# Cross-attention, routed expert feed-forward, second cross-attention and cyclic coupling over tokens

A Trainium2 kernel in raw Bass, and a series of changes to it. Each change is traced through the code, then its result is given.

The kernel runs as one block with an instruction stream per engine, and the streams are ordered only by named semaphores that count up through both layers. Each attention layer goes over token tiles in steps of four `g` values: PE computes scores and transposes, act the exponentials, pool the normalisation, and the DVE the maxima, copies out of PSUM and residual sums. Between the layers tokens are routed to experts in slots, and pool gathers the expert rows back two per token for the DVE's `mix` calls, which overlap layer 1. A final coupling stage runs `CYCLES` rounds over four blocks of four tiles, where the DVE forms coefficients, pool most of the twist, and PE and act a small network. PSUM is one tensor of eight banks, `banks`, which the phases share by position.

## The inputs

The reference program's inputs, by name, type and shape:

~~~text
x: float32 [2, 1024, 256]
ctx_768: float32 [2, 154, 192]
g_xattn: float32 [2]
g_ffn: float32 [2]
L0_xattn_Wq: float32 [256, 1024]
L0_xattn_Wk: float32 [192, 1024]
L0_xattn_Wv: float32 [192, 1024]
L0_xattn_Wo: float32 [1024, 256]
L0_xattn_bo: float32 [256]
L0_ffn_W1: float32 [8, 256, 1024]
L0_ffn_b1: float32 [8, 1024]
L0_ffn_W2: float32 [8, 512, 256]
L0_ffn_b2: float32 [8, 256]
L0_ffn_Wr: float32 [256, 8]
L0_ffn_br: float32 [8]
L1_xattn_Wq: float32 [256, 1024]
L1_xattn_Wk: float32 [192, 1024]
L1_xattn_Wv: float32 [192, 1024]
L1_xattn_Wout: float32 [1024, 256]
L1_xattn_bout: float32 [256]
L1_ffn_cn_w1: float32 [256, 256]
L1_ffn_cn_b1: float32 [256]
L1_ffn_cn_w2: float32 [256, 128]
L1_ffn_cn_b2: float32 [128]
L1_ffn_cn_w3: float32 [128, 64]
L1_ffn_cn_b3: float32 [64]
L1_ffn_cn_w4: float32 [64, 1]
L1_ffn_cn_b4: float32 [1]
L1_ffn_gc_w1: float32 [256, 128]
L1_ffn_gc_b1: float32 [128]
L1_ffn_gc_w2: float32 [128, 64]
L1_ffn_gc_b2: float32 [64]
L1_ffn_gc_w3: float32 [64, 1]
L1_ffn_gc_b3: float32 [1]
L1_ffn_adaptive_range: float32 [1]
~~~

## The kernel

This version passes the check below. Parts that the changes do not touch are left out, as marked.

~~~python
from contextlib import ExitStack
import numpy as np
import concourse.bass as bass
from concourse import mybir
F32 = mybir.dt.float32
U32 = mybir.dt.uint32
ALU = mybir.AluOpType
ACT = mybir.ActivationFunctionType
AX = mybir.AxisListType
P = 128
EPS = 1e-5
class Attention:
    def __init__(self, index, heads_per_step, keys, remainder_width, scale, bodies):
        self.index = index
        self.hs = heads_per_step
        self.dh = 256 // heads_per_step
        self.keys = keys
        self.rw = remainder_width
        self.chunks = 4 // heads_per_step
        self.rem = keys - 128 * self.chunks
        self.width = 128 * self.chunks + remainder_width
        self.scale = scale
# ... lines 23 to 25 left out
def flamingo(nc, t_in, out):
    B, S, D = t_in["x"].shape
    T = B * S
    NT = T // P
    DK = D // P
    _, NKEY, DC = t_in["ctx_768"].shape
    CK = DC // 2
    KEYS = B * NKEY
    INNER = t_in["L0_xattn_Wq"].shape[1]
    NC = INNER // P
    E, _, H2 = t_in["L0_ffn_W1"].shape
    H = H2 // 2
    HK = H // P
# ... lines 39 to 44 left out
    STEPS = 4 * NT
    TOP = 2
    SLOTS = (TOP * T + E * (P - 1)) // P
    assert SLOTS % 2 == 1
    with ExitStack() as ctx:
        def sb(name, shape, dt=F32):
            return ctx.enter_context(nc.sbuf_tensor(name, shape, dt))
        sems = {}
        def sem(name):
            if name not in sems:
                sems[name] = ctx.enter_context(nc.semaphore(name))
            return sems[name]
        banks = ctx.enter_context(nc.psum_tensor("banks", [P, 8, 512], F32))
# ... lines 58 to 73 left out
        BLK = 4 * P
        NB = T // BLK
        CYCLES = 3
# ... lines 77 to 91 left out
        V = reg_a.part(2 * NC * 3 * P, "p (b c i n) -> p b c i n", b=2, c=NC, i=3)
# ... lines 93 to 190 left out
        xn_rows = nc.dram_tensor("xn_rows", [T, D], F32, kind="Internal").ap()
        y_slots = nc.dram_tensor("y_slots", [SLOTS * P, D], F32, kind="Internal").ap()
# ... lines 193 to 204 left out
        block = ctx.enter_context(nc.Block())
        def finals(eng, *names_counts):
            for name, count in names_counts:
                eng.wait_ge(sem(name), count)
        def load_keys_values(eng, layer):
            for w, dst, name in (("Wk", Wk, "wk_in"), ("Wv", Wv, "wv_in")):
                src = t_in[f"L{layer}_xattn_{w}"].rearrange("(k p) n -> p k n", p=CK)
                eng.dma_start(dst, src).then_inc(sem(name), 16)
        def load_attention(eng, layer):
            n = f"L{layer}_xattn_"
            eng.dma_start(Wq[:], t_in[n + "Wq"].rearrange("(k p) n -> p k n", p=P)).then_inc(sem("wq_in"), 16)
            wo, bo = ("Wo", "bo") if layer == 0 else ("Wout", "bout")
            eng.dma_start(Wo[:], t_in[n + wo].rearrange("(k p) n -> p k n", p=P)).then_inc(sem("wo_in"), 16)
            eng.dma_start(gated_bo[:], t_in[n + bo].partition_broadcast(P)).then_inc(sem("bo_in"), 16)
        def kv_units(L):
            units = [("k", c, 0) for c in range(NC)]
# ... lines 221 to 228 left out
        def kv_bank(n):
            return banks[:, n % 4] if n < NC else banks[:, 4 + (n - NC) % 3]
        def pe_kv(pe, L, kinds):
            base = KV0 * L.index
            pe.wait_ge(sem("wk_in"), 16 * (L.index + 1))
            for n, (kind, a, half) in enumerate(kv_units(L)):
# ... lines 235 to 239 left out
                if n >= (4 if n < NC else NC + 3):
                    pe.wait_ge(sem("kv_sb"), base + n - (3 if n < NC else 2))
                bank = kv_bank(n)
                for k in range(2):
                    if kind == "k":
                        o, l, r = bank[:, 0:KEYS], Wk[:, k, a * P:(a + 1) * P], ctxT[:, k, :]
                    else:
                        r = Wv[:, k, half * 512:(half + 1) * 512]
                        start = a * (NKEY if L.index == 0 else P)
                        l = ctxT[:, k, start:start + P] if kind == "v" else (
                            ctx_rem[:, k, a, :] if L.index == 0 else ctx_rem1[:, k, :])
                        o = bank
                    mm = pe.matmul(o, l, r, start=(k == 0), stop=(k == 1))
                mm.then_inc(sem("kv_ps"), 1)
        def dve_kv(dve, L, kinds, halves=range(NC)):
            base = KV0 * L.index
            for n, (kind, a, half) in enumerate(kv_units(L)):
                if kind not in kinds or a not in halves:
                    continue
                dve.wait_ge(sem("kv_ps"), base + n + 1)
                bank = kv_bank(n)
                if kind == "k" and L.index == 0:
                    for i in range(2):
                        rows = slice(64 * i, 64 * i + 64)
                        last = dve.tensor_scalar_mul(K0[rows, :, a, i * NKEY:(i + 1) * NKEY],
                                                     bank[rows, 0:KEYS].rearrange("p (b n) -> p b n", b=2), L.scale)
                elif kind == "k":
                    last = dve.tensor_scalar(K1[:, a, 0:KEYS], bank[:, 0:KEYS], L.scale, 0.0, ALU.mult, ALU.add,
                                             accum_out=kmean[:, a:a + 1])
                elif kind == "v" and L.index == 0:
                    for i in range(2):
                        last = dve.tensor_copy(
                            V[:, a, half * 4:half * 4 + 4, i, i * 64:(i + 1) * 64],
                            bank.rearrange("p (c i n) -> p c i n", c=4, i=2)[:, :, i, :])
                elif kind == "v":
                    last = dve.tensor_copy(V[:, 0, half * 4:half * 4 + 4, a, :],
                                           bank.rearrange("p (c n) -> p c n", c=4))
                else:
                    for j in range(L.hs):
                        rows = slice(L.rw * j, L.rw * (j + 1))
                        blk = (2 * j) // L.hs
                        col = (j * L.dh) % P
                        for g in range(2):
                            last = dve.tensor_copy(
                                V[rows, a, half * 4 + 2 * g + blk, 2, col:col + L.dh],
                                bank[rows, (g * L.hs + j) * L.dh:(g * L.hs + j + 1) * L.dh])
                last.then_inc(sem("kv_sb"), 1)
        def bodies(eng, L, emit):
            for first, end, peeled, before, batch, after in L.bodies:
                if peeled:
# ... lines 290 to 293 left out
        def pe_scores(pe, L, s, g, r, b):
            for u in range(2):
                K = K0[:, b, 2 * g + u, :] if L.index == 0 else K1[:, 2 * g + u, :]
                mm = pe.matmul(scores[:, g % 2, u, 0:L.score_cols], q[:, r, 2 * g + u, :], K, start=True, stop=True)
            mm.then_inc(sem("s_ps"), 1)
        def pe_transpose_x(pe, src):
            for k in range(DK):
                mm = pe.transpose(misc_ps[:, k * P:(k + 1) * P], src[:, k * P:(k + 1) * P], ident[:])
            mm.then_inc(sem("xt_ps"), 1)
        def pe_q(pe, r, half):
            for c in range(4):
                for k in range(DK):
# ... lines 306 to 323 left out
        def pe_attention(pe, L):
# ... lines 325 to 332 left out
            pe_q(pe, 0, 1)
            pe.wait_ge(sem("kv_sb"), KV0 * L.index + NC)
            if L.index == 1:
                pe.wait_ge(sem("kmean_done"), 1)
# ... lines 337 to 402 left out
            pe_out(pe, 1)
        def stats_of(dve, t, which, slot=None):
            into = stats[:, t, :] if slot is None else loop_stats[:, slot, :]
            dve.bn_stats(into, tile_of(x, t)).then_inc(sem(f"stats_{which}"), 1)
        def aggregate(dve, t, which, count, signal=True, slot=None):
            if count is not None:
                dve.wait_ge(sem(f"stats_{which}"), count)
            into = mean_var[:, t] if slot is None else moments[:, slot]
            a = dve.bn_aggr(into, stats[:, t, :] if slot is None else loop_stats[:, slot, :])
            if signal:
                a.then_inc(sem(f"var_{which}"), 1)
        def pool_rstd(pool, t, n, which, count, slot=None):
            at = slice(t, t + n) if isinstance(t, int) else bass.ds(t, n)
            source = mean_var[:, at] if slot is None else moments[:, slot:slot + 1]
            pool.wait_ge(sem(f"var_{which}"), count)
            pool.tensor_tensor(mean_var[:, at], source, zero_eps[:, :].unsqueeze(1).broadcast_to([P, n, 2]), ALU.add)\
                .then_inc(sem(f"shift_{which}"), 1)
            pool.wait_ge(sem(f"shift_{which}"), count)
            pool.tensor_tensor(rstd[:, at], mean_var[:, at, 1], minus_half[:, 0:n], ALU.pow)\
                .then_inc(sem(f"rstd_{which}"), 1)
        OUT = NT - 1
# ... lines 424 to 429 left out
        def dve_normalize(dve, t):
            dve.tensor_scalar(xn[:], tile_of(x, t), column_of(mean_var[:, :, 0], t), column_of(rstd, t),
                              ALU.subtract, ALU.mult).then_inc(sem("xn_ready"), 1)
        def mix(dve, t, r, c):
            if c == 0:
                dve.wait_ge(sem(f"gathered{r}"), 32 * (t // 2 + 1) if isinstance(t, int) else (t - r) * 16 + 32)
            else:
                dve.wait_ge(sem("mixed_first"), t + 1)
            w = weight[:, 2 + c, :]
            dve.scalar_tensor_tensor(tile_of(x, t), y_pair[:, r, c, :], column_of(w, t), tile_of(x, t),
                                     ALU.mult, ALU.add).then_inc(sem("mixed" if c else "mixed_first"), 1)
        def dve_attention(dve, L):
            t0, s0 = NT * L.index, STEPS * L.index
            if L.index == 0:
                dve.wait_ge(sem("x_first"), 16)
                for t in range(4):
                    stats_of(dve, t, "in")
                for t in range(4):
                    aggregate(dve, t, "in", 4, t == 3)
                dve.wait_ge(sem("kv_zero"), 1)
            else:
                dve.wait_ge(sem("kv_zero"), 2)
            dve_kv(dve, L, "k")
            def mixed_pair(t):
                for n in (t, t + 1):
                    for c in range(TOP):
                        mix(dve, n, n % 2, c)
                for n in (t, t + 1):
                    dve.wait_ge(sem("mixed"), n + 1)
                    stats_of(dve, n, "in")
                for n in (t, t + 1):
                    aggregate(dve, n, "in", NT + t + 2, n == t + 1)
            if L.index == 1:
                dve_kv(dve, L, "v", (0,))
                mixed_pair(0)
                dve_kv(dve, L, "v", (1,))
            if L.index == 1:
                dve.wait_ge(sem("kv_sb"), KV0 + NC)
                dve.tensor_scalar_mul(K1[:, :, KEYS], kmean[:, :], -1.0 / (3 * KEYS)).then_inc(sem("kmean_done"), 1)
            dve.wait_ge(sem("rstd_in"), 1 if L.index == 0 else 3)
            dve_normalize(dve, 0)
            dve.wait_ge(sem("xt_ps"), t0 + 1)
            dve_normalize(dve, 1)
            if L.index == 1:
                mixed_pair(2)
            if L.index == 0:
                dve.wait_ge(sem("x_rest"), 16)
                for t in range(4, NT):
                    stats_of(dve, t, "in")
                for t in range(4, NT):
                    aggregate(dve, t, "in", NT, t == NT - 1)
            def row_max(g, s):
                dve.wait_ge(sem("s_ps"), s0 + s + 1)
                if L.index == 0:
                    dve.tensor_reduce(negmax[:, g % 2, :].rearrange("p (u i) -> p u i", u=2),
                                      scores[:, g % 2, :, 0:KEYS].rearrange("p u (i n) -> p u i n", i=2),
                                      AX.X, ALU.max, negate=True).then_inc(sem("bias_ready"), 1)
                    return
                m = scores[:, g % 2, :, KEYS]
                dve.tensor_reduce(negmax[:, g % 2, 0:2], scores[:, g % 2, :, 0:KEYS], AX.X, ALU.max,
                                  negate=True).then_inc(sem("negmax_done"), 1)
                dve.wait_ge(sem("negmax_done"), s + 1)
                dve.tensor_tensor(shifted[:, g % 2, 0:2], negmax[:, g % 2, 0:2], m,
                                  ALU.subtract).then_inc(sem("shifted_done"), 1)
                dve.wait_ge(sem("shifted_done"), s + 1)
                dve.tensor_tensor(bias1[:, g % 2, 0:2], shifted[:, g % 2, 0:2], m, ALU.add).then_inc(sem("bias_ready"), 1)
            row_max(0, 0)
            dve_kv(dve, L, "vr" if L.index == 0 else "r")
            if L.index == 0:
                dve.wait_ge(sem("rstd_in"), 2)
            def evacuate_probsT(s, parity):
                dve.wait_ge(sem("pt_ps"), s0 + s + 1)
                dve.tensor_copy(probsT[:, parity, 0:512], probsT_ps[:, 0:512]).then_inc(sem("pt_sb_dve"), 1)
            def evacuate_o(s, g, r):
                dve.wait_ge(sem("o_ps"), s0 + s + 1)
                dve.tensor_copy(oT[:, r, 2 * g:2 * g + 2, :],
                                o_ps[:, 0:2 * P].rearrange("p (u n) -> p u n", u=2)).then_inc(sem("o_sb"), 1)
            def add_y(t, r):
                dve.wait_ge(sem("y_ps"), t0 + t + 1)
                dve.wait_ge(sem("xb_ready"), t0 + t + 1)
                dve.scalar_tensor_tensor(tile_of(x, t), misc_ps[:, 0:D], gates[:, L.index:L.index + 1],
                                         x_biased[:, r, :], ALU.mult, ALU.add).then_inc(sem("y_done"), 1)
            def emit(i, first, last, before, batch, after):
                for r in range(2):
                    t = 2 * i + r
                    t_first, t_last = first and r == 0, last and r == 1
                    for g in range(4):
                        s = 4 * t + g
                        mixing = L.index == 1 and (not isinstance(t, int) or t + 4 < NT)
                        if g == 0 and not first:
                            dve.wait_ge(sem("y_done"), t0 + t - 1)
                        if g == 2 and not first:
                            dve.wait_ge(sem("stats_out"), t0 + t - 1)
                        if g == 2 and mixing:
                            dve.wait_ge(sem("mixed"), t + 5)
                        if g == 3 and mixing:
                            dve.wait_ge(sem("stats_in"), NT + 1 + t + 4)
                        dve.wait_ge(sem("p_exp"), s0 + s + 1)
                        dve.reciprocal(recip[:, g % 2, 0:L.hs], sums[:, g % 2, 0:L.hs]).then_inc(sem("recip_ready"), 1)
                        if not (t_last and g == 3):
                            row_max((g + 1) % 4, s + 1)
                        if not (t_first and g == 0):
                            evacuate_probsT(s - 1, (g - 1) % 2)
                        if not (t_first and g < 2):
                            evacuate_o(s - 2, (g - 2) % 4, r if g >= 2 else 1 - r)
                        if g == 0 and not first:
                            stats_of(dve, t - 2, "out", slot=r)
                        if g == 0 and mixing:
                            mix(dve, t + 4, r, 0)
                        if g == 1 and not last:
                            dve.wait_ge(sem("xt_ps"), t0 + t + 2)
                            if L.index == 1:
                                dve.wait_ge(sem("rstd_in"), max(4, t + 3) if isinstance(t, int) else t + 3)
                            dve_normalize(dve, t + 2)
                        if g == 1 and mixing:
                            mix(dve, t + 4, r, 1)
                        if g == 2 and not first:
                            aggregate(dve, t - 2, "out", None, slot=r)
                        if g == 2 and mixing:
                            stats_of(dve, t + 4, "in", slot=2 + r)
                        if g == 3 and not t_first:
                            add_y(t - 1, 1 - r)
                        if L.index == 1 and isinstance(t, int) and t >= NT - 5 and g < 3:
                            early = 3 * (t - (NT - 5)) + g
                            if early <= t - 3:
                                dve.wait_ge(sem("rstd_out"), OUT + early + 1)
                                first_cur(dve, early)
                        if g == 3 and mixing:
                            aggregate(dve, t + 4, "in", None, slot=2 + r)
# ... lines 559 to 568 left out
        def act_attention(act, L):
# ... lines 570 to 573 left out
            def evacuate_probsT(s, parity):
                act.wait_ge(sem("pt_ps"), s0 + s + 1)
                act.copy(probsT[:, parity, 512:640], probsT_ps[:, 512:640]).then_inc(sem("pt_sb_act"), 1)
            def evacuate_q(t, r, half):
                act.wait_ge(sem("q_ps"), 2 * (t0 + t) + half + 1)
                act.copy(q[:, r, 4 * half:4 * half + 4, :],
                         misc_ps.rearrange("p (c n) -> p c n", c=4)).then_inc(sem("q_sb"), 1)
# ... lines 581 to 594 left out
            def emit(i, first, last, before, batch, after):
                for r in range(2):
                    t = 2 * i + r
                    t_first, t_last = first and r == 0, last and r == 1
                    for g in range(4):
                        s = 4 * t + g
                        if not (t_last and g == 3):
                            if not (t_first and g == 0):
                                act.wait_ge(sem("p_norm"), s0 + s)
                            exponentials((g + 1) % 4, s + 1)
                        if not (t_first and g == 0):
                            evacuate_probsT(s - 1, (g - 1) % 2)
                        if not t_last:
                            if g == 0:
                                evacuate_xT(t + 1, 1 - r)
                            if g == 1:
                                evacuate_q(t + 1, 1 - r, 0)
                            if g == 2:
                                evacuate_q(t + 1, 1 - r, 1)
            bodies(act, L, emit)
            evacuate_probsT(STEPS - 1, 1)
        def slots_now(pool, t, r, reused):
            if isinstance(t, int):
                now = slot[:, :, t]
            else:
                now = slot[:, :, bass.ds(t, 1)].rearrange("p c a -> p (c a)")
            if reused is not None:
                pool.wait_ge(sem("mixed"), reused if not isinstance(reused, int) else t - 1)
            pool.tensor_copy(slot_now[:, r, :], now).then_inc(sem("slot_now_ready"), 1)
        def gather(pool, t, r):
# ... lines 625 to 628 left out
        def pool_attention(pool, L):
            t0, s0 = NT * L.index, STEPS * L.index
            def emit(i, first, last, before, batch, after):
                for r in range(2):
                    t = 2 * i + r
                    for g in range(4):
                        s = 4 * t + g
                        pool.wait_ge(sem("recip_ready"), s0 + s + 1)
                        gathering = L.index == 1 and (not isinstance(t, int) or t + 5 < NT)
                        if g == 1 and gathering:
                            pool.wait_ge(sem("slot_now_ready"), t + 6)
                        if not (first and r == 0 and g < 2):
                            pool.wait_ge(sem("pt_ps"), s0 + s - 1)
                        pr = probs[:, g % 2, :].rearrange("p (j n) -> p j n", j=L.hs)
                        whole = normed[:, g % 2, 0:512].rearrange("p (j n) -> p j n", j=L.hs)
                        rest = normed[:, g % 2, 512:640].rearrange("p (j n) -> p j n", j=L.hs)
                        rc = recip[:, g % 2, 0:L.hs].unsqueeze(2)
                        split = L.chunks * P
                        pool.tensor_tensor(whole, pr[:, :, 0:split], rc.broadcast_to([P, L.hs, split]), ALU.mult)
                        pool.tensor_tensor(rest, pr[:, :, split:L.width], rc.broadcast_to([P, L.hs, L.rw]),
                                           ALU.mult).then_inc(sem("p_norm"), 1)
                        if L.index == 1 and g == 0 and (not isinstance(t, int) or 1 <= t <= NT - 4):
                            pool_rstd(pool, t + 3, 1, "in", t + 4, slot=3 - r)
                        if g == 0 and gathering:
                            slots_now(pool, t + 5, 1 - r, t + 4)
                        if g == 1 and gathering:
                            gather(pool, t + 5, 1 - r)
                        if g == 3 and not first:
                            pool_rstd(pool, t - 2, 1, "out", OUT * L.index + t - 1, slot=r)
                        if g == 2:
                            pool.wait_ge(sem("xn_ready"), t0 + t + 1)
                            if not first:
                                pool.wait_ge(sem("y_done"), t0 + t - 1)
                            pool.tensor_tensor(x_biased[:, r, :], tile_of(x, t), gated_bo[:],
                                               ALU.add).then_inc(sem("xb_ready"), 1)
            if L.index == 0:
                pool.wait_ge(sem("eps_ready"), 1)
                pool_rstd(pool, 0, 4, "in", 1)
                pool.wait_ge(sem("gates_ready"), 1)
                pool.wait_ge(sem("bo_in"), 16)
                pool.tensor_tensor(gated_bo[:], gated_bo[:], gates[:, 0:1].broadcast_to([P, D]), ALU.mult)\
                    .then_inc(sem("gbo_ready"), 1)
                pool_rstd(pool, 4, NT - 4, "in", 2)
                pool.wait_ge(sem("gbo_ready"), 1)
            else:
                pool.wait_ge(sem("bo_in"), 32)
                pool.tensor_tensor(gated_bo[:], gated_bo[:], gates[:, 1:2].broadcast_to([P, D]), ALU.mult)\
                    .then_inc(sem("gbo_ready"), 1)
                pool_rstd(pool, 2, 2, "in", 4)
                pool.wait_ge(sem("gbo_ready"), 2)
            bodies(pool, L, emit)
            pool_rstd(pool, NT - 2, 2, "out", OUT * (L.index + 1))
        def pe_routing(pe):
            pe.wait_ge(sem("wr_in"), 32)
            pe.wait_ge(sem("y_done"), NT)
            for n in range(NT + 3):
                if n < NT:
                    pe.wait_ge(sem("xe_ready"), n + 1)
                    if n >= 4:
# ... lines 688 to 709 left out
        def dve_routing(dve):
# ... lines 711 to 716 left out
            for t in range(NT):
                dve.tensor_scalar(xn_all[:, t, :], x[:, t, :], mean_var[:, t, 0:1], rstd[:, t:t + 1],
                                  ALU.subtract, ALU.mult).then_inc(sem("xe_ready"), 1)
            dve.wait_ge(sem("logit_ps"), NT)
            link(dve.tensor_tensor(logits[:], misc_ps[:, 0:NT * E].rearrange("p (t e) -> p t e", t=NT),
# ... lines 722 to 733 left out
            link(last)
            dve.tensor_tensor(either[:], chosen[:, 0], chosen[:, 1], ALU.add).then_inc(sem("either_ready"), 1)
            dve.wait_ge(sem("rank_ps"), 1)
            link(dve.tensor_copy(totals[:], banks[:, 5, 0:NT * E].rearrange("p (t e) -> p t e", t=NT)))
# ... lines 738 to 746 left out
            link(dve.tensor_reduce(owner_f[:], owner_cmp, AX.X, ALU.add))
            dve.tensor_scalar(owner[:], owner_f[:], float(E - 1), None, ALU.min).then_inc(sem("owner_ready"), 1)
            link(dve.tensor_tensor(tiles_base[:], tiles_end[:], tiles_of[:], ALU.subtract))
            link(dve.tensor_tensor(place_i[:], upto[:], totals[:], ALU.subtract))
# ... lines 751 to 776 left out
            link(dve.tensor_scalar_mul(weight[:, 2, :], weight[:, 0, :], gates[:, 2:3]))
            dve.tensor_tensor(weight[:, 3, :], weight[:, 1, :], weight[:, 2, :], ALU.mult).then_inc(sem("weight_ready"), 1)
        def act_routing(act):
            for t in range(NT):
# ... lines 781 to 785 left out
            act.activation(weight[:, 1, :], weight[:, 0, :], ACT.Exp).then_inc(sem("margin_exp"), 1)
        def slot_bodies(eng, emit):
            emit(0)
            with eng.Fori(1, SLOTS // 2 - 1) as i:
# ... lines 790 to 804 left out
            def emit(i):
                first = isinstance(i, int) and i == 0
                for j, r in body_tiles(i):
                    sp.wait_ge(sem("ey_sb"), j + 1)
                    sp.dma_start(tile_of(ys, j), y_slot[:, r]).then_inc(sem(f"ey_out{r}"), 16)
# ... lines 810 to 831 left out
            def emit(i):
                first = isinstance(i, int) and i == 0
                for j, r in body_tiles(i):
                    final = not is_tile(j + 1)
                    if not final:
                        e_next = owner_of(pe, j + 1)
                        pe.wait_ge(sem("xgt_sb"), j + 2)
                        if not (first and r == 0):
                            pe.wait_ge(sem("a_read"), j)
                        hidden(e_next, 1 - r, 0)
                    pe.wait_ge(sem("act_ready"), j + 1)
                    if not first:
                        pe.wait_ge(sem("at_sb"), j - 1)
                    for k in range(HK):
                        mm = pe.transpose(banks[:, 4 + r, k * P:(k + 1) * P], a_act[:, r, k * P:(k + 1) * P], ident[:])
                    mm.then_inc(sem("at_ps"), 1)
                    if not final:
                        if not (first and r == 0):
                            pe.wait_ge(sem("g_read"), j)
                        hidden(e_next, 1 - r, 1)
                    if is_tile(j + 2):
                        turn_x(j + 2, i + 1, r)
                    e = owner_of(pe, j)
                    pe.wait_ge(sem("at_sb"), j + 1)
                    if not (first and r == 0):
                        pe.wait_ge(sem("ey_sb"), j)
                    for k in range(HK):
                        w = W2[:, bass.ds(e, 1), k, :].rearrange("p a n -> p (a n)")
                        mm = pe.matmul(o_ps[:, 0:D], actT[:, r, k, :], w, start=(k == 0), stop=(k == HK - 1))
                    mm.then_inc(sem("ey_ps"), 1)
# ... lines 862 to 872 left out
            def emit(i):
                first = isinstance(i, int) and i == 0
                for j, r in body_tiles(i):
                    act.wait_ge(sem("at_ps"), j + 1)
                    if not first:
                        act.wait_ge(sem("ey_ps"), j - 1)
                    act.copy(actT[:, r], banks[:, 4 + r, :].rearrange("p (k n) -> p k n", k=HK)).then_inc(sem("at_sb"), 1)
                    if is_tile(j + 1):
                        silu(j + 1, 1 - r)
                    if is_tile(j + 2):
                        evacuate_x(j + 2, r)
# ... lines 884 to 900 left out
            def emit(i):
                first = isinstance(i, int) and i == 0
                for j, r in body_tiles(i):
                    if is_tile(j + 1):
                        inputs(j + 1, 1 - r, not (first and r == 0))
                    e = owner_of(dve, j)
                    dve.wait_ge(sem("ey_ps"), j + 1)
                    if not first:
                        dve.wait_ge(sem(f"ey_out{r}"), 16 * i)
                    dve.tensor_tensor(y_slot[:, r], o_ps[:, 0:D], b2[:, bass.ds(e, 1), :].rearrange("p a n -> p (a n)"),
                                      ALU.add).then_inc(sem("ey_sb"), 1)
# ... lines 912 to 928 left out
            def emit(i):
                first = isinstance(i, int) and i == 0
                for j, r in body_tiles(i):
                    if is_tile(j + 2):
                        pool.wait_ge(sem("xgt_ps"), j + 1)
                        pool.wait_ge(sem("token_now_ready"), j + 3)
                    pool.wait_ge(sem("silu_done"), j + 1)
                    pool.wait_ge(sem("g_read"), j + 1)
                    pool.tensor_tensor(a_act[:, r, :], a_act[:, r, :], g_act[:, r, :], ALU.mult).then_inc(sem("act_ready"), 1)
                    if is_tile(j + 2):
                        gather_x(r)
                    if is_tile(j + 3):
                        pool.wait_ge(sem(f"xg_in{1 - r}"), 16 * (i + 1 + r))
                        tokens_now(j + 3, 1 - r)
# ... lines 943 to 960 left out
        LOADS = 16
        ORDER = [("turn", 0), ("turn", 1), ("l1", 0), ("turn", 2), ("l1", 1), ("turn", 3), ("l2", 0), ("l1", 2),
                 ("l2", 1), ("l3", 0), ("l1", 3), ("l2", 2), ("l3", 1), ("l4", 0), ("l2", 3), ("l3", 2), ("l4", 1),
                 ("l3", 3), ("l4", 2), ("l4", 3)]
        def cycles(eng, emit):
            emit(0)
            with eng.Fori(1, CYCLES - 1) as c:
                emit(c)
            emit(CYCLES - 1)
        def is_first(c):
            return isinstance(c, int) and c == 0
        def is_last(c):
            return isinstance(c, int) and c == CYCLES - 1
        def pe_coupling(pe):
            def stage(kind, j, c):
                if kind == "turn":
                    if is_first(c):
                        pe.wait_ge(sem("cur_first"), 4 * j + 4)
                    else:
                        pe.wait_ge(sem("cur_ready"), NB * (c - 1) + j + 1)
                    for k in range(DK):
                        for t in range(4):
# ... lines 983 to 1020 left out
            def emit(c):
                for kind, j in ORDER:
                    if is_first(c) and (kind, j) in AFTER:
                        global_layer(AFTER.index((kind, j)))
                    if is_first(c) and (kind, j) == ("l1", NB - 1):
                        pe.wait_ge(sem("g_sb"), 3)
                    stage(kind, j, c)
            cycles(pe, emit)
        AFTER = [("l1", 2), ("l2", 1), ("l3", 0)]
        def act_coupling(act):
# ... lines 1031 to 1033 left out
            def global_layer(n):
# ... lines 1035 to 1037 left out
                if n < 2:
                    act.activation(dst, src, ACT.Gelu, bias=bias).then_inc(sem("g_sb"), 1)
                else:
                    act.activation(dst, src, ACT.Tanh, bias=bias, scale=0.5).then_inc(sem("g_sb"), 1)
            def stage(kind, j, c):
                if kind == "turn":
# ... lines 1044 to 1059 left out
                elif kind == "l3":
                    act.wait_ge(sem("l3_ps"), NB * c + j + 1)
                    act.activation(h3T[0:64, j, :], banks[0:64, 2 * j + 1, :], ACT.Gelu, bias=cb3).then_inc(sem("l3_sb"), 1)
                else:
                    act.wait_ge(sem("l4_ps"), NB * c + j + 1)
                    act.activation(tf[:, 4 * j:4 * j + 4], banks[:, 2 * j, 0:4], ACT.Tanh, bias=half_b4,
                                   scale=0.5).then_inc(sem("tf_ready"), 1)
            def emit(c):
                for kind, j in ORDER:
                    if is_first(c) and (kind, j) in AFTER:
                        global_layer(AFTER.index((kind, j)))
                    stage(kind, j, c)
            cycles(act, emit)
        def first_cur(dve, t):
            dve.tensor_scalar(tile_of(cur, t), tile_of(x, t), column_of(mean_var[:, :, 0], t), column_of(rstd, t),
                              ALU.subtract, ALU.mult).then_inc(sem("cur_first"), 1)
        def dve_coupling(dve):
            dve.wait_ge(sem("rstd_out"), 2 * OUT)
            for t in (NT - 3, NT - 2, NT - 1):
# ... lines 1079 to 1083 left out
            dve.tensor_scalar_mul(slope[:, 1:2], reach, -0.3)
            dve.tensor_copy(gw3_wide, gw3.broadcast_to([64, P])).then_inc(sem("gw3_wide_ready"), 1)
            dve.wait_ge(sem("turn_sb"), NB)
            sums_of = block_sum.rearrange("p k (b j) -> p k b j", b=B)
            dve.tensor_reduce(mean_sum, sums_of, AX.X, ALU.add).then_inc(sem("level_step"), 1)
            dve.wait_ge(sem("level_step"), 1)
            dve.tensor_scalar_mul(mean_sb, mean_sum, 1.0 / S).then_inc(sem("mean_sb"), 1)
            dve.wait_ge(sem("g_sb"), 3)
            dve.tensor_scalar(level_part, g3, reach, 0.7, ALU.mult, ALU.mult).then_inc(sem("level_step"), 1)
            dve.wait_ge(sem("level_step"), 2)
            dve.tensor_scalar(level[:, 0, :], level_part, 1.0, 0.1, ALU.mult, ALU.add)
            dve.tensor_scalar(level[:, 1, :], level_part, -1.0, -0.1, ALU.mult, ALU.add).then_inc(sem("level_step"), 1)
            dve.wait_ge(sem("level_step"), 3)
            def coefficients(j, c):
                b = j // (NB // B)
                tiles = slice(4 * j, 4 * j + 4)
                dve.wait_ge(sem("tf_ready"), NB * c + j + 1)
                t2 = tf[:, tiles].unsqueeze(2).broadcast_to([P, 4, 2])
                dve.tensor_scalar(coef[:, tiles, 0:4:3], t2, slope[:, 0:1], level[:, 0, b:b + 1], ALU.mult, ALU.add)
                dve.tensor_scalar(coef[:, tiles, 1:3], t2, slope[:, 1:2], level[:, 1, b:b + 1], ALU.mult, ALU.add)\
                    .then_inc(sem("coef_ready"), 1)
            def twisted(j):
                return twist[:, 4 * j:4 * j + 4, :]
            def update(j, c):
                tiles = slice(4 * j, 4 * j + 4)
                dve.wait_ge(sem("twist_ready"), NB * c + j + 1)
                dve.tensor_tensor(cur[:, tiles, :], cur[:, tiles, :], twisted(j), ALU.add)\
                    .then_inc(sem("cur_ready"), 1)
            def gain(j, source, name):
                tiles = slice(4 * j, 4 * j + 4)
                dve.scalar_tensor_tensor(x[:, tiles, :], source, gates[:, 3:4], x[:, tiles, :],
                                         ALU.mult, ALU.add).then_inc(sem(name), 1)
            def last_twist(j):
                dve.wait_ge(sem("coef_ready"), NB * (CYCLES - 1) + j + 1)
                twist_half(dve, j, 1).then_inc(sem("half_twisted"), 1)
                dve.wait_ge(sem("half_twisted"), j + 1)
                dve.wait_ge(sem("twist_ready"), NB * (CYCLES - 1) + j + 1)
                dve.wait_ge(sem("x_partial"), j + 1)
                gain(j, twisted(j), "x_final")
            def emit(c):
                if is_last(c):
                    for j in range(NB):
                        dve.wait_ge(sem("cur_ready"), NB * (c - 1) + j + 1)
                        gain(j, cur[:, 4 * j:4 * j + 4, :], "x_partial")
                    for j in range(NB):
                        coefficients(j, c)
                        last_twist(j)
                    return
                coefficients(0, c)
                coefficients(1, c)
                update(0, c)
                coefficients(2, c)
                coefficients(3, c)
                for j in range(1, NB):
                    update(j, c)
            cycles(dve, emit)
        def twist_half(eng, j, h):
            tiles = slice(4 * j, 4 * j + 4)
            src = slice(128, 256) if h == 0 else slice(0, 128)
            return eng.tensor_tensor(
                twist[:, tiles, h * 128:(h + 1) * 128].rearrange("p t (s n) -> p t s n", s=2),
                cur[:, tiles, src].rearrange("p t (s n) -> p t s n", s=2),
                coef[:, tiles, 2 * h:2 * h + 2].unsqueeze(3).broadcast_to([P, 4, 2, 64]), ALU.mult)
        def pool_coupling(pool):
            def emit(c):
                for j in range(NB):
                    pool.wait_ge(sem("coef_ready"), NB * c + j + 1)
                    half = twist_half(pool, j, 0)
                    if not is_last(c):
                        half = twist_half(pool, j, 1)
                    half.then_inc(sem("twist_ready"), 1)
            cycles(pool, emit)
        @block.sync
        def _(sp):
            xs = t_in["x"].rearrange("b s d -> (b s) d").rearrange("(t p) d -> p t d", p=P)
            c2 = t_in["ctx_768"].rearrange("b s d -> (b s) d")
            sp.dma_start(ctx_rows[:, 0:2], c2[0:256].rearrange("(r p) d -> p r d", p=P)).then_inc(sem("ctx_in"), 16)
            sp.dma_start(ctx_rows[0:KEYS - 256, 2], c2[256:KEYS]).then_inc(sem("ctx_in"), 16)
            sp.dma_start(x[:, 0:4], xs[:, 0:4]).then_inc(sem("x_first"), 16)
            load_keys_values(sp, 0)
            for name, g in (("g_xattn", 0), ("g_ffn", 2)):
                sp.dma_start(gates[:, g:g + 2], t_in[name].partition_broadcast(P)).then_inc(sem("gates_in"), 16)
            load_attention(sp, 0)
            sp.dma_start(x[:, 4:NT], xs[:, 4:NT]).then_inc(sem("x_rest"), 16)
# ... lines 1168 to 1172 left out
            sp.dma_start(b1[:], t_in["L0_ffn_b1"].rearrange("e n -> (e n)").partition_broadcast(P)
                         .rearrange("p (e n) -> p e n", e=E)).then_inc(sem("b12_in"), 16)
            sp.dma_start(b2[:], t_in["L0_ffn_b2"].rearrange("e n -> (e n)").partition_broadcast(P)
                         .rearrange("p (e n) -> p e n", e=E)).then_inc(sem("b12_in"), 16)
            sp.dma_start(W2[:], t_in["L0_ffn_W2"].rearrange("e (k p) n -> p e k n", p=P)).then_inc(sem("w2_in"), 16)
            sp_experts(sp)
            for r in range(2):
                sp.wait_ge(sem(f"ey_out{r}"), 16 * ((SLOTS + 1 - r) // 2))
            load_attention(sp, 1)
            sp.wait_ge(sem("mixed"), 4)
            load_coupling(sp)
            outs = out.rearrange("b s d -> (b s) d").rearrange("(t p) d -> p t d", p=P)
            for j in range(NB):
                sp.wait_ge(sem("x_final"), j + 1)
                sp.dma_start(outs[:, 4 * j:4 * j + 4], x[:, 4 * j:4 * j + 4]).then_inc(sem("stored"), 16)
            sp.wait_ge(sem("stored"), 16 * NB)
        @block.gpsimd
        def _(pool):
            pool.memset(ident[:], 0.0).then_inc(sem("ident_zero"), 1)
# ... lines 1192 to 1211 left out
            pool.memset(V, 0.0).then_inc(sem("kv_zero"), 1)
            pool.memset(probs, 0.0).then_inc(sem("pads_zero"), 1)
            pool_attention(pool, L0)
            pool_experts(pool)
            pool.wait_ge(sem("ey_sb"), SLOTS)
            pool.memset(V[:, 0, :, 2, :], 0.0).then_inc(sem("kv_zero"), 1)
            for r in range(2):
                pool.wait_ge(sem(f"ey_out{r}"), 16 * ((SLOTS + 1 - r) // 2))
            for t in range(5):
                if t == 2:
                    pool_rstd(pool, 0, 2, "in", 3)
                slots_now(pool, t, t % 2, None if t < 2 else t - 1)
                pool.wait_ge(sem("slot_now_ready"), t + 1)
                gather(pool, t, t % 2)
                if t == 1:
                    pool.memset(probs, 0.0).then_inc(sem("pads_zero"), 1)
            pool_attention(pool, L1)
            pool_coupling(pool)
        @block.scalar
        def _(act):
            act.wait_ge(sem("gates_in"), 32)
            act.activation(gates[:], gates[:], ACT.Tanh).then_inc(sem("gates_ready"), 1)
            act_attention(act, L0)
            act_routing(act)
# ... lines 1236 to 1275 left out
_INS = ["x", "ctx_768", "g_xattn", "g_ffn"] + [f"L0_xattn_{n}" for n in ("Wq", "Wk", "Wv", "Wo", "bo")] \
# ... lines 1277 to 1280 left out
def kernel(**inputs):
# ... lines 1282 to 1285 left out
    for name in _INS:
        a = np.ascontiguousarray(inputs[name])
        arrays[f"in_{name}"] = a
        aps[name] = nc.dram_tensor(f"in_{name}", a.shape, mybir.dt.from_np(a.dtype), kind="ExternalInput").ap()
    shape = arrays["in_x"].shape
    out = nc.dram_tensor("out", shape, F32, kind="ExternalOutput").ap()
# ... lines 1292 to 1295 left out
~~~

## The check

Each version is built for the chip and then run in the instruction-level simulator with its race detector on. The run must end, and the outputs must be finite and agree with the reference within bounds. A version can fail by a data race (a PSUM bank conflict among them), a semaphore race, a deadlock, NaN or inf, wrong values, a read of memory that it has not written, or a refusal by the build. The simulator fills memory that was never written with NaN and refuses most reads of bytes that still belong to an earlier tile.

## Change 1, to the kernel above

~~~diff
--- before.py
+++ after.py
@@ -1066,7 +1066,7 @@
                                    scale=0.5).then_inc(sem("tf_ready"), 1)
             def emit(c):
                 for kind, j in ORDER:
-                    if is_first(c) and (kind, j) in AFTER:
+                    if isinstance(c, int) and (kind, j) in AFTER:
                         global_layer(AFTER.index((kind, j)))
                     stage(kind, j, c)
             cycles(act, emit)
@@ -1102,33 +1102,12 @@
                 dve.tensor_scalar(coef[:, tiles, 0:4:3], t2, slope[:, 0:1], level[:, 0, b:b + 1], ALU.mult, ALU.add)
                 dve.tensor_scalar(coef[:, tiles, 1:3], t2, slope[:, 1:2], level[:, 1, b:b + 1], ALU.mult, ALU.add)\
                     .then_inc(sem("coef_ready"), 1)
-            def twisted(j):
-                return twist[:, 4 * j:4 * j + 4, :]
             def update(j, c):
                 tiles = slice(4 * j, 4 * j + 4)
                 dve.wait_ge(sem("twist_ready"), NB * c + j + 1)
-                dve.tensor_tensor(cur[:, tiles, :], cur[:, tiles, :], twisted(j), ALU.add)\
+                dve.tensor_tensor(cur[:, tiles, :], cur[:, tiles, :], twist[:, tiles, :], ALU.add)\
                     .then_inc(sem("cur_ready"), 1)
-            def gain(j, source, name):
-                tiles = slice(4 * j, 4 * j + 4)
-                dve.scalar_tensor_tensor(x[:, tiles, :], source, gates[:, 3:4], x[:, tiles, :],
-                                         ALU.mult, ALU.add).then_inc(sem(name), 1)
-            def last_twist(j):
-                dve.wait_ge(sem("coef_ready"), NB * (CYCLES - 1) + j + 1)
-                twist_half(dve, j, 1).then_inc(sem("half_twisted"), 1)
-                dve.wait_ge(sem("half_twisted"), j + 1)
-                dve.wait_ge(sem("twist_ready"), NB * (CYCLES - 1) + j + 1)
-                dve.wait_ge(sem("x_partial"), j + 1)
-                gain(j, twisted(j), "x_final")
             def emit(c):
-                if is_last(c):
-                    for j in range(NB):
-                        dve.wait_ge(sem("cur_ready"), NB * (c - 1) + j + 1)
-                        gain(j, cur[:, 4 * j:4 * j + 4, :], "x_partial")
-                    for j in range(NB):
-                        coefficients(j, c)
-                        last_twist(j)
-                    return
                 coefficients(0, c)
                 coefficients(1, c)
                 update(0, c)
@@ -1137,22 +1116,23 @@
                 for j in range(1, NB):
                     update(j, c)
             cycles(dve, emit)
-        def twist_half(eng, j, h):
-            tiles = slice(4 * j, 4 * j + 4)
-            src = slice(128, 256) if h == 0 else slice(0, 128)
-            return eng.tensor_tensor(
-                twist[:, tiles, h * 128:(h + 1) * 128].rearrange("p t (s n) -> p t s n", s=2),
-                cur[:, tiles, src].rearrange("p t (s n) -> p t s n", s=2),
-                coef[:, tiles, 2 * h:2 * h + 2].unsqueeze(3).broadcast_to([P, 4, 2, 64]), ALU.mult)
+            for j in range(NB):
+                tiles = slice(4 * j, 4 * j + 4)
+                dve.wait_ge(sem("cur_ready"), NB * (CYCLES - 1) + j + 1)
+                dve.scalar_tensor_tensor(x[:, tiles, :], cur[:, tiles, :], gates[:, 3:4], x[:, tiles, :],
+                                         ALU.mult, ALU.add).then_inc(sem("x_final"), 1)
         def pool_coupling(pool):
-            def emit(c):
+            with pool.Fori(0, CYCLES) as c:
                 for j in range(NB):
+                    tiles = slice(4 * j, 4 * j + 4)
                     pool.wait_ge(sem("coef_ready"), NB * c + j + 1)
-                    half = twist_half(pool, j, 0)
-                    if not is_last(c):
-                        half = twist_half(pool, j, 1)
-                    half.then_inc(sem("twist_ready"), 1)
-            cycles(pool, emit)
+                    for h in range(2):
+                        src = slice(128, 256) if h == 0 else slice(0, 128)
+                        p = pool.tensor_tensor(
+                            twist[:, tiles, h * 128:(h + 1) * 128].rearrange("p t (s n) -> p t s n", s=2),
+                            cur[:, tiles, src].rearrange("p t (s n) -> p t s n", s=2),
+                            coef[:, tiles, 2 * h:2 * h + 2].unsqueeze(3).broadcast_to([P, 4, 2, 64]), ALU.mult)
+                    p.then_inc(sem("twist_ready"), 1)
         @block.sync
         def _(sp):
             xs = t_in["x"].rearrange("b s d -> (b s) d").rearrange("(t p) d -> p t d", p=P)
~~~

The change runs act's global_layer in every cycle whose c is a Python int, returns all twisting to pool in one Fori, and forms x once from the final cur. Two things are to be checked: whether each global_layer call on act reads a bank that still holds PE's matching result, and whether pool's twist_ready and dve's cur_ready order all accesses to twist and cur in every cycle.

`cycles` calls `emit` with 0 and, at the end, with `CYCLES - 1`, which is 2, so `isinstance(c, int)` holds in cycle 2 as it does in cycle 0. Act's `global_layer` receives only `n`, so in cycle 2 its waits carry cycle 0's counts and pass at once. PE calls its own `global_layer` under `is_first(c)` alone. The same condition guards `pe.wait_ge(sem("g_sb"), 3)`, which keeps `("l1", NB - 1)` off the bank of the global results. Block 3 works in banks `2 * j` and `2 * j + 1`, that is 6 and 7.

In cycle 2 act reads that bank again before its `("l1", 2)` stage. PE's work through `("l1", 3)` consumes act's output of `("turn", 3)`, `("l2", 0)` and earlier entries, all ahead of that read in `ORDER`. Nothing orders the read and PE's write, a collision by the PSUM page of the Trainium skill.

For `twist` and `cur`, pool posts `twist_ready` after both halves, `update` waits for `NB * c + j + 1`, and the next cycle's coefficients descend from a turn that waited for `cur_ready`. That place holds; the bank is raced for.

Verdict: it fails with a data race.

Result: the version failed with a data race.

~~~text
PsumBankConflict: PSUM bank conflict (core 0): PE WRITE(banks) and the earlier Activation READ(banks) both use PSUM bank 7, partitions 0-31, and nothing orders them: the earlier instruction is Activation instruction #785 and engine PE is only synchronized with Activation instructions through #784. Two engines may not access one 2048-byte PSUM bank within the same 32-partition quadrant at the same time, reads included and whether or not their bytes overlap (here partitions 0-127 on Activation and 0-127 on PE): the bank is one single-ported RAM per partition and the hardware does not arbitrate. On trn2 the NEFF runs to completion and NRT reports TRAINIUM_NC_ERROR_TYPE_PSUM_COLLISION (NRT_EXEC_COMPLETED_WITH_ERR, code 1004), a colliding read can return corrupted data and a colliding Activation or DVE write is mostly dropped; measured for every pairing of a PE write, an Activation read or write and a DVE read or write in one block, clean across quadrants and across banks. Order the two with a semaphore wait, or put them on different banks. (neuron-cc's scheduler fences such pairs, in a pass concourse does not run; Tile serializes the accesses to each PSUM bank.)
[cut]
~~~

## Change 2, to the kernel above

~~~diff
--- before.py
+++ after.py
@@ -470,8 +470,6 @@
             dve_normalize(dve, 0)
             dve.wait_ge(sem("xt_ps"), t0 + 1)
             dve_normalize(dve, 1)
-            if L.index == 1:
-                mixed_pair(2)
             if L.index == 0:
                 dve.wait_ge(sem("x_rest"), 16)
                 for t in range(4, NT):
@@ -494,7 +492,7 @@
                 dve.wait_ge(sem("shifted_done"), s + 1)
                 dve.tensor_tensor(bias1[:, g % 2, 0:2], shifted[:, g % 2, 0:2], m, ALU.add).then_inc(sem("bias_ready"), 1)
             row_max(0, 0)
-            dve_kv(dve, L, "vr" if L.index == 0 else "r")
+            dve_kv(dve, L, "vr")
             if L.index == 0:
                 dve.wait_ge(sem("rstd_in"), 2)
             def evacuate_probsT(s, parity):
@@ -539,7 +537,7 @@
                         if g == 1 and not last:
                             dve.wait_ge(sem("xt_ps"), t0 + t + 2)
                             if L.index == 1:
-                                dve.wait_ge(sem("rstd_in"), max(4, t + 3) if isinstance(t, int) else t + 3)
+                                dve.wait_ge(sem("rstd_in"), max(3, t + 2) if isinstance(t, int) else t + 2)
                             dve_normalize(dve, t + 2)
                         if g == 1 and mixing:
                             mix(dve, t + 4, r, 1)
@@ -648,7 +646,7 @@
                         pool.tensor_tensor(rest, pr[:, :, split:L.width], rc.broadcast_to([P, L.hs, L.rw]),
                                            ALU.mult).then_inc(sem("p_norm"), 1)
                         if L.index == 1 and g == 0 and (not isinstance(t, int) or 1 <= t <= NT - 4):
-                            pool_rstd(pool, t + 3, 1, "in", t + 4, slot=3 - r)
+                            pool_rstd(pool, t + 3, 1, "in", t + 3, slot=3 - r)
                         if g == 0 and gathering:
                             slots_now(pool, t + 5, 1 - r, t + 4)
                         if g == 1 and gathering:
~~~

The change drops mixed_pair(2) in layer 1, passes "vr" to the later dve_kv call in both layers, and lowers one rstd_in wait and one pool_rstd count by one. Two things are to be checked: whether mixed_first, mixed and var_in still reach every count waited for, and whether each layer-1 v unit is copied into V once, from a bank still holding it.

`mixed_pair(0)` brings `mixed` to 2. Pool's prologue calls `slots_now` for tile 4, which waits for `mixed` at 3. The DVE's next mix is `mix(dve, t + 4, r, 0)` at `t` 0, which waits `gathered0` for 96, the gather that pool issues after that very wait. This is a deadlock, but it lies behind the other place: normalising tiles 0 and 1 needs only `rstd_in` 3, posted at `t == 2`, and the later `dve_kv` precedes the first `emit`.

Layer 1 has k units 0 to 7, v units 8 to 11 and r units from 12. `kv_bank` gives units 9 and 12 the same bank, 5. The calls with `(0,)` and `(1,)` have already copied every v unit, so `kv_sb` has passed `base + 10` and PE may write unit 12.

The `"vr"` call copies unit 8 again, from a bank that unit 11 has taken, and then unit 9, waiting only for `kv_ps` at `base + 10`. The wait for unit 12, `base + 13`, comes later in the same call. PE's write and the DVE's read of bank 5 are unordered.

Verdict: it fails with a data race.

Result: the version failed with a data race.

~~~text
PsumBankConflict: PSUM bank conflict (core 0): DVE READ(banks) and the earlier PE WRITE(banks) both use PSUM bank 5, partitions 0-31, and nothing orders them: the earlier instruction is PE instruction #1976 and engine DVE is only synchronized with PE instructions through #1974. Two engines may not access one 2048-byte PSUM bank within the same 32-partition quadrant at the same time, reads included and whether or not their bytes overlap (here partitions 0-127 on PE and 0-127 on DVE): the bank is one single-ported RAM per partition and the hardware does not arbitrate. On trn2 the NEFF runs to completion and NRT reports TRAINIUM_NC_ERROR_TYPE_PSUM_COLLISION (NRT_EXEC_COMPLETED_WITH_ERR, code 1004), a colliding read can return corrupted data and a colliding Activation or DVE write is mostly dropped; measured for every pairing of a PE write, an Activation read or write and a DVE read or write in one block, clean across quadrants and across banks. Order the two with a semaphore wait, or put them on different banks. (neuron-cc's scheduler fences such pairs, in a pass concourse does not run; Tile serializes the accesses to each PSUM bank.)
[cut]
~~~

## Change 3, to the kernel above

~~~diff
--- before.py
+++ after.py
@@ -539,7 +539,7 @@
                         if g == 1 and not last:
                             dve.wait_ge(sem("xt_ps"), t0 + t + 2)
                             if L.index == 1:
-                                dve.wait_ge(sem("rstd_in"), max(4, t + 3) if isinstance(t, int) else t + 3)
+                                dve.wait_ge(sem("rstd_in"), max(3, t + 2) if isinstance(t, int) else t + 2)
                             dve_normalize(dve, t + 2)
                         if g == 1 and mixing:
                             mix(dve, t + 4, r, 1)
~~~

The change lowers by one the rstd_in count that dve awaits in layer 1 before dve_normalize(dve, t + 2). Two things are to be checked: whether pool_rstd(pool, 2, 2, "in", 4) has finished before the peeled steps normalize tiles 2 and 3, and whether for later t some chain of waits orders pool's writes of mean_var and rstd for tile t + 2 before that read.

Pool issues `pool_rstd(pool, 2, 2, "in", 4)` before `bodies`, ahead of the multiplication that posts step 0's `p_norm`. By the GPSIMD page of the Trainium skill each core finishes its share of one instruction before the next, and an instruction completes when all eight cores have. So that `p_norm` implies a finished `ALU.pow`. At `t` 0, `g == 1`, the DVE first runs `evacuate_probsT(s - 1, (g - 1) % 2)`, which waits `pt_ps` for `s0 + 1`, PE's transpose of the `normed` that this multiplication wrote. Tile 2 is ordered, although `rstd_in` is asked only for 3.

For `t` from 1 on, at `g == 1` the DVE waits `p_exp` for `s0 + 4 * t + 2`. Act reaches that exponential after `act.wait_ge(sem("p_norm"), s0 + s)` with `s` = `4 * t`, which covers pool's step `t - 1`, `g == 3`.

Tile 3 was finished before `bodies`, and each later tile `t + 2` gets its `pool_rstd` at step `t - 1`, `g == 0`, ahead of that `p_norm`. Pool's next `"in"` call writes tile `t + 3`, other columns. Every read follows its write.

Verdict: it passes the check.

Result: the version passed the check.

## Change 4, on top of change 3

~~~diff
--- before.py
+++ after.py
@@ -494,7 +494,7 @@
                 dve.wait_ge(sem("shifted_done"), s + 1)
                 dve.tensor_tensor(bias1[:, g % 2, 0:2], shifted[:, g % 2, 0:2], m, ALU.add).then_inc(sem("bias_ready"), 1)
             row_max(0, 0)
-            dve_kv(dve, L, "vr" if L.index == 0 else "r")
+            dve_kv(dve, L, "vr")
             if L.index == 0:
                 dve.wait_ge(sem("rstd_in"), 2)
             def evacuate_probsT(s, parity):
@@ -648,7 +648,7 @@
                         pool.tensor_tensor(rest, pr[:, :, split:L.width], rc.broadcast_to([P, L.hs, L.rw]),
                                            ALU.mult).then_inc(sem("p_norm"), 1)
                         if L.index == 1 and g == 0 and (not isinstance(t, int) or 1 <= t <= NT - 4):
-                            pool_rstd(pool, t + 3, 1, "in", t + 4, slot=3 - r)
+                            pool_rstd(pool, t + 3, 1, "in", t + 3, slot=3 - r)
                         if g == 0 and gathering:
                             slots_now(pool, t + 5, 1 - r, t + 4)
                         if g == 1 and gathering:
@@ -671,11 +671,7 @@
                 pool_rstd(pool, 4, NT - 4, "in", 2)
                 pool.wait_ge(sem("gbo_ready"), 1)
             else:
-                pool.wait_ge(sem("bo_in"), 32)
-                pool.tensor_tensor(gated_bo[:], gated_bo[:], gates[:, 1:2].broadcast_to([P, D]), ALU.mult)\
-                    .then_inc(sem("gbo_ready"), 1)
-                pool_rstd(pool, 2, 2, "in", 4)
-                pool.wait_ge(sem("gbo_ready"), 2)
+                pool_rstd(pool, 0, 4, "in", 3)
             bodies(pool, L, emit)
             pool_rstd(pool, NT - 2, 2, "out", OUT * (L.index + 1))
         def pe_routing(pe):
~~~

The change passes "vr" to layer 1's later dve_kv, lowers a pool_rstd count, and replaces pool's layer-1 gated_bo preparation and pool_rstd over tiles 2 and 3 with pool_rstd(pool, 0, 4, "in", 3). Two things are to be checked: whether gated_bo holds layer 1's loaded, gated bias when x_biased is formed, and whether each pool_rstd reads final moments and shifts each tile once.

`load_attention(sp, 1)` loads layer 1's bias into `gated_bo` and posts `bo_in`. Pool no longer waits for 32 nor multiplies by `gates[:, 1:2]`, so `x_biased` would take an ungated bias at `g == 2`. That fault stands behind pool's call ahead of `bodies`.

In `pool_rstd` the count is also what `shift_in` must reach. Layer 0 posts `shift_in` twice, and `pool_rstd(pool, 0, 2, "in", 3)`, still in the prologue, posts the third. The new `pool_rstd(pool, 0, 4, "in", 3)` posts the fourth from its `ALU.add` but waits for 3, which is already there. Its `ALU.pow` therefore reads `mean_var` with no wait on the add just issued. The add also shifts tiles 0 and 1 a second time, and `var_in` 3 covers only those two; tiles 2 and 3 are aggregated under 4.

The `"vr"` call copies v units again from reused banks, but the DVE reaches it only after all of `mixed_pair(2)` and `row_max(0, 0)`. Pool's call needs just `mixed` 3, from tile 2's mix, so the unordered read of `mean_var` is met first.

Verdict: it fails with a data race.

Result: the version failed with a data race.

~~~text
RaceCondition: Single-core race (core 0)
READ(mean_var) without proper synchronization with prior op WRITE(mean_var) which is Pool instruction #339, but this READ is only synchronized with Pool instructions through #336.
Prior Instruction I-770 :  PL TensorTensor wait:S[var_in]>=3 out=[dt.float32@mean_var_set:[[32, 128], [1, 8]]] in=[dt.float32@mean_var_set:[[32, 128], [1, 8]], dt.float32@zero_eps_set:[[2, 128], [0, 4], [1, 2]]] op=AluOpType.add  update:S[shift_in]++1
Current Instruction I-772 :  PL TensorTensor wait:S[shift_in]>=3 out=[dt.float32@rstd_set:[[16, 128], [1, 4]]] in=[dt.float32@mean_var_set+1:[[32, 128], [2, 4]], dt.float32@minus_half_set:[[16, 128], [1, 4]]] op=AluOpType.pow  update:S[rstd_in]++1
~~~
